# A change to a kernel

A Trainium2 kernel in Tile for eight cores. Each change is traced through the code before it is run; then its result is given, and at the end why.

## The inputs

From the reference program:

~~~python
kernel_name = 'mk_vit_tower_d1_tok_img512_r4_fbbe28'
~~~

The reference program's inputs, by name, type and shape, before any split over the cores:

~~~text
x: bfloat16 [8, 1, 128, 128]
L0_tok_W1_w: bfloat16 [128, 256]
L0_tok_W1_b: bfloat16 [128]
L0_tok_W1_sw: bfloat16 [128, 256]
L0_tok_W1_sb: bfloat16 [128]
L0_tok_W2_w: bfloat16 [128, 256]
L0_tok_W2_b: bfloat16 [128]
L0_tok_W2_sw: bfloat16 [128, 256]
L0_tok_W2_sb: bfloat16 [128]
L0_tok_W3_w: bfloat16 [128, 128]
L0_tok_W3_b: bfloat16 [128]
L0_tok_eps_in1: bfloat16 [256]
L0_tok_eps_out1: bfloat16 [128]
L0_tok_eps_in2: bfloat16 [256]
L0_tok_eps_out2: bfloat16 [128]
L0_attn_Wqkv: bfloat16 [384, 128]
L0_attn_bqkv: bfloat16 [384]
L0_attn_Wproj: bfloat16 [128, 128]
L0_attn_bproj: bfloat16 [128]
L0_ffn_ln_g: bfloat16 [128]
L0_ffn_ln_b: bfloat16 [128]
L0_ffn_wg_group: bfloat16 [128, 4]
L0_ffn_wg_inner: bfloat16 [4, 128, 8]
L0_ffn_W1: bfloat16 [4, 8, 128, 512]
L0_ffn_b1: bfloat16 [4, 8, 512]
L0_ffn_W2: bfloat16 [4, 8, 512, 128]
L0_ffn_b2: bfloat16 [4, 8, 128]
L0_ffn_gln_g: bfloat16 [4, 128]
L0_ffn_gln_b: bfloat16 [4, 128]
~~~

## The kernel

This version passes the check below. Lines that stand in the diff are not repeated here, as marked.

~~~python
import math
import ml_dtypes
import numpy as np
from concourse import bass, mybir
BF = mybir.dt.bfloat16
F32 = mybir.dt.float32
A = mybir.ActivationFunctionType
OP = mybir.AluOpType
AX = mybir.AxisListType
EPS = 1e-5
EPS2 = EPS * EPS / (1 + EPS)
def input_shard_spec():
    g = ("core_a", "core_b")
    return {
        "x": (("core_a", "core_b", "hbm"), None, None, None),
        "L0_ffn_W1": (g, "hbm", None, None),
        "L0_ffn_W2": (g, "hbm", None, None),
        "L0_ffn_b1": (g, "hbm", None),
        "L0_ffn_b2": (g, "hbm", None),
    }
def _hilo(a):
    hi = a.astype(ml_dtypes.bfloat16)
    lo = (a - hi.astype(np.float64)).astype(ml_dtypes.bfloat16)
    return hi, lo
def _consts():
    bf = ml_dtypes.bfloat16
    perm = np.zeros((128, 128))
    for i in range(64):
        perm[2 * i, 2 * i + 1] = -1.0
        perm[2 * i + 1, 2 * i] = 1.0
    pos = np.arange(64, dtype=np.float64)[:, None]
    div = np.exp(np.arange(0, 128, 2, dtype=np.float64) * (-math.log(10000.0) / 128))
    pe = np.stack([np.sin(pos * div), np.cos(pos * div)], -1).reshape(64, 128)
    h1, l1 = _hilo((pe - pe.mean(1, keepdims=True)).T)
    h2, l2 = _hilo(pe)
    c1 = np.concatenate([perm.T.astype(bf), h1, l1, np.concatenate([h2, l2], 0)], 1).astype(bf)
    fr = 1.0 / 10000.0 ** (np.arange(0, 16, 2, dtype=np.float64) / 16)
    th = np.outer(np.arange(64, dtype=np.float64), fr)
    idx = (np.arange(128) % 16) // 2
    m0 = np.arange(128) % 32 < 16
    cf = np.zeros((128, 132), np.float32)
    cf[:, 0:64] = np.cos(th)[:, idx].T
    cf[:, 64:128] = np.sin(th)[:, idx].T
    cf[:, 128] = 0.25 * m0
    cf[:, 129] = 0.25 * ~m0
    cf[:, 130] = np.where(m0, math.log(0.25), -200.0)
    cf[:, 131] = np.where(m0, -200.0, math.log(0.25))
    return c1, cf, np.eye(40, 32).astype(bf)
def kernel(tc, ins, outs):
    nc = tc.nc
    T, V, S, G, SP = nc.tensor, nc.vector, nc.scalar, nc.gpsimd, nc.sync
    out = outs[0]
    c1_d, cf_d, sel_d = [nc.inline_tensor(a, name=n) for a, n in zip(_consts(), ("c1", "cf", "sel"))]
    i_ = lambda n: ins["L0_" + n]
    col = lambda d: d.rearrange("(c p) -> p c", p=128)
    with (
        tc.manual_schedule(),
        tc.sbuf_pool(name="sb", bufs=1) as pool,
        tc.psum_pool(name="ps", bufs=1) as pp,
    ):
        def sb(shape, dt, name):
            return pool.tile(shape, dt, name=name)
        def mm(o, l, r, start=True, stop=True, **k):
            return T.matmul(o, l, r, start=start, stop=stop, **k)
        bc = lambda ap, n: ap.to_broadcast([128, n])
        zall = sb([128, 8, 64], BF, "zall")
# ... lines 67 to 81 stand in the diff
        cf = sb([128, 132], F32, "cf")
        w1 = sb([128, 256], BF, "w1")
        w2 = sb([128, 256], BF, "w2")
        sw1 = sb([128, 256], BF, "sw1")
        sw2 = sb([128, 256], BF, "sw2")
        eps = sb([128, 6], BF, "eps")
        bb = sb([128, 2], BF, "bb")
        sbb = sb([128, 2], BF, "sbb")
        w3 = sb([128, 128], BF, "w3")
        wqkv = sb([128, 3, 128], BF, "wqkv")
        wproj = sb([128, 128], BF, "wproj")
        bcols = sb([128, 5], BF, "bcols")
        wgi = sb([128, 4, 8], BF, "wgi")
        wgg = sb([128, 4], BF, "wgg")
        lng = sb([128, 2], BF, "lng")
        glng = sb([128, 4], BF, "glng")
        glnb = sb([40, 128], BF, "glnb")
        fw1 = sb([128, 4, 512], BF, "fw1")
        fw2 = sb([128, 4, 4, 128], BF, "fw2")
        fb1 = sb([128, 4, 4], BF, "fb1")
# ... lines 102 to 123 stand in the diff
        ld(lng[:, 1:2], col(i_("ffn_ln_b")))
        ld(wgi[:], i_("ffn_wg_inner").rearrange("g d e -> d g e"))
        ld(wgg[:], i_("ffn_wg_group")[:, :])
        ld(fw1[:], i_("ffn_W1").rearrange("a b d h -> d (a b) h"))
        ld(fb1[:], i_("ffn_b1").rearrange("a b (p c) -> p (a b) c", c=4))
        ld(fw2[:], i_("ffn_W2").rearrange("a b (p c) d -> p (a b) c d", c=4))
        ld(fb2[:], i_("ffn_b2").rearrange("a b d -> d (a b)"))
        ld(glng[:], i_("ffn_gln_g").rearrange("g d -> d g"))
        V.memset(glnb[:], 0.0)
# ... lines 133 to 147 stand in the diff
        V.memset(epsc[:, 2:3], 2.0**-60)
        epsr = sb([1, 2], F32, "epsr")
        V.memset(epsr[:, 0:1], EPS2)
# ... lines 151 to 156 stand in the diff
        V.memset(browb[:], 0.0)
        V.memset(browb[:, 36:40], -1e30)
        gwall = sb([128, 40], F32, "gwall")
        V.memset(gwall[:], 0.0)
        vblk = sb([128, 640], BF, "vblk")
        oblk = sb([128, 640], BF, "oblk")
        V.memset(vblk[:], 0.0)
        V.memset(oblk[:], 0.0)
        def blk(tl, s2):
            v = tl[s2 * 64 : s2 * 64 + 64, :].rearrange("p (a x) -> p a x", x=320)[:, :, s2 * 32 : s2 * 32 + 288]
            return v.rearrange("p a (t y) -> p a t y", y=144)[:, :, :, 0:16]
        for s2 in range(2):
            V.memset(blk(oblk, s2), 1.0)
        V.tensor_scalar(out=cen, in0=eye, scalar1=-1.0 / 128, scalar2=None, op0=OP.add)
        eye2 = sb([128, 64], BF, "eye2")
# ... lines 172 to 279 stand in the diff
        V.tensor_tensor(out=km[:], in0=rot[:, 1, :], in1=rsm[:, 2, :], op=OP.mult)
# ... lines 281 to 333 stand in the diff
        rz = sb([128, 64], F32, "rz")
# ... lines 335 to 380 stand in the diff
            sems=7,
        ) as cc:
            inc = cc.remote_dma_broadcast_einops(zall[:], zT[:], remote_sem=cc.sems[0], repeat="R p f -> S p R f")
            cc.wait_inc(cc.sems[0], inc, acquire=[zall[:]])
            lg = sb([64, 5, 8], F32, "lg")
            lgf = lg[:].rearrange("p a b -> p (a b)")
            V.scalar_tensor_tensor(
                out=lgf[:, 0:32], in0=plr[:, 0:32], scalar=rn[:, 0:1], in1=browb[:, 0:32], op0=OP.mult, op1=OP.add
            )
# ... lines 390 to 396 stand in the diff
                    mm(pb1[:, e, c : c + 1], w1v[:, e, c, :], lng[:, 1:2])
            dm(6)
            m8 = sb([64, 5, 8], F32, "m8")
            for i in range(5):
                V.max(out=m8[:, i, :], in_=lg[:, i, :])
            dl = sb([64, 45], F32, "dl")
            V.tensor_tensor(
                out=dl[:, 0:40].rearrange("p (a b) -> p a b", a=5), in0=lg[:], in1=m8[:, :, 0:1].to_broadcast([64, 5, 8]),
                op=OP.subtract,
            )
            V.tensor_tensor(out=dl[:, 40:45], in0=m8[:, :, 1], in1=m8[:, :, 0], op=OP.subtract)
            ex = sb([64, 45], F32, "ex")
            S.activation(ex[:], dl[:], A.Exp)
            mk = sb([64, 5, 8], F32, "mk")
            V.tensor_tensor(out=mk[:], in0=lg[:], in1=m8[:, :, 1:2].to_broadcast([64, 5, 8]), op=OP.is_ge)
            fb1f = sb([128, 4, 4], F32, "fb1f")
            V.tensor_tensor(out=fb1f[:], in0=pb1, in1=fb1[:], op=OP.add)
            fb2f = sb([128, 4], F32, "fb2f")
            V.tensor_copy(fb2f[:], fb2[:])
            glngf = sb([128, 4], F32, "glngf")
            V.tensor_copy(glngf[:], glng[:])
            sm = sb([64, 5], F32, "sm")
            V.tensor_scalar(out=sm[:], in0=ex[:, 40:45], scalar1=1.0, scalar2=None, op0=OP.add)
            V.tensor_tensor(out=mk[:], in0=ex[:, 0:40].rearrange("p (a b) -> p a b", a=5), in1=mk[:], op=OP.mult)
            V.reciprocal(out=sm[:], in_=sm[:])
            wt = sb([64, 5, 8], BF, "wt")
            V.tensor_tensor(out=wt[:], in0=mk[:], in1=sm[:].unsqueeze(2).to_broadcast([64, 5, 8]), op=OP.mult)
            zf = zall[:].rearrange("p a b -> p (a b)")
# ... lines 425 to 438 stand in the diff
                else:
                    V.tensor_scalar(
# ... lines 441 to 456 stand in the diff
                    recs[e][:], se[:], remote_sem=cc.sems[2 + e], rearrange="R p S f -> S p R f"
                )
                cc.wait_inc(cc.sems[2 + e], inc, acquire=[recs[e][:]])
# ... lines 460 to 466 stand in the diff
            inc = cc.remote_dma_broadcast_einops(wall[:], wtT[:], remote_sem=cc.sems[1], repeat="R p f -> S p R f")
            cc.wait_inc(cc.sems[1], inc, acquire=[wall[:]])
            up(0, 3, False)
            up(1, 0, True)
            up(1, 1, False)
            up(1, 2, True)
            up(1, 3, False)
            down(0)
            up(2, 0, True)
            gates(0)
            up(2, 1, False)
            up(2, 2, True)
            send(0)
            down(1)
            up(2, 3, False)
            gates(1)
            up(3, 0, True)
            send(1)
            down(2)
            up(3, 1, False)
            gates(2)
            up(3, 2, True)
            send(2)
# ... lines 490 to 503 stand in the diff
                for h in range(2):
                    mm(py, cen, recs[e][:, h::2, :], start=False, stop=e == 3 and h == 1)
            sq3 = sb([128, 4, 64], BF, "sq3")
# ... lines 507 to 513 stand in the diff
            S.activation(r3[:], pv3, A.Ln, bias=epsc[:, 0:1])
            S.activation(r3[:], r3[:], A.Exp, scale=-0.5)
            tg = sb([128, 4, 64], BF, "tg")
            V.tensor_tensor(out=tg[:], in0=yg[:], in1=r3[:], op=OP.mult)
            for g in range(4):
                mm(res, tg[:, g, :], eye, start=False, stop=g == 3)
            fin = sb([64, 128], BF, "fin")
            V.scalar_tensor_tensor(out=fin[:], in0=fr[:], scalar=rn[:, 1:2], in1=res, op0=OP.mult, op1=OP.add)
# ... lines 522 to 524 stand in the diff
~~~

## The check

Each version is built for the chip and then run in the instruction-level simulator with its race detector on. The run must end, and the outputs must be finite and agree with the reference within bounds. A version can fail by a data race, a semaphore race, a deadlock, NaN or inf, wrong values, a read of memory that it has not written, or a refusal by the build. The simulator fills memory that was never written with NaN and refuses most reads of bytes that still belong to an earlier tile. Tile gives a tile its slot at its first write; tiles of one tag take their slots in the order in which the code first writes them, while other ready work may be reordered; a deadlock over slots is found when the kernel is built.

## Change 1, to the kernel above

~~~diff
--- before.py
+++ after.py
@@ -67,15 +67,11 @@
         wall = sb([40, 8, 64], BF, "wall")
         recs = [sb([128, 8, 64], BF, f"rec{e}") for e in range(4)]
         every = sb([64, 8, 128], BF, "every")
-        P0 = pp.tile([128, 512], F32, name="P0")
-        P1 = pp.tile([128, 512], F32, name="P1")
-        P2 = pp.tile([128, 512], F32, name="P2")
-        PS = pp.tile([128, 4, 512], F32, name="PS")
-        P7 = pp.tile([128, 512], F32, name="P7")
-        P3, P4, P5, P6 = (PS[:, k, :] for k in range(4))
-        P7 = P7[:]
-        hct = P0[:, 0:64]
-        res = P1[0:64, 0:128]
+        hct_ = pp.tile([128, 512], F32, name="hct")
+        res_ = pp.tile([128, 512], F32, name="res")
+        hct, res = hct_[:, 0:64], res_[0:64, 0:128]
+        def bank(pl, name, tag, bufs):
+            return pl.tile([128, 512], F32, name=name, tag=tag, bufs=bufs)
         xt = sb([8, 8, 256], BF, "xt")
         cc1 = sb([128, 640], BF, "cc1")
         cen, eye = cc1[:, 0:128], cc1[:, 128:256]
@@ -102,22 +98,30 @@
         fb2 = sb([128, 4], BF, "fb2")
         selt = sb([40, 4], BF, "selt")
         S.preload_act_table_set("natural_log_exp_and_others")
-        G.dma_start(out=eps[:, 4:5], in_=col(i_("tok_eps_out1")))
-        G.dma_start(out=eps[:, 5:6], in_=col(i_("tok_eps_out2")))
+        onesb = sb([128, 128], BF, "onesb")
+        V.memset(onesb[:], 1.0)
+        G.affine_select(
+            out=eye, in_=onesb[:], pattern=[[-1, 128]], compare_op=OP.is_equal, fill=0.0, base=0, channel_multiplier=1
+        )
+        G.dma_start(out=eps[:, 0:2], in_=col(i_("tok_eps_in1")))
+        G.dma_start(out=eps[:, 2:4], in_=col(i_("tok_eps_in2")))
+        for k in range(2):
+            G.dma_start(out=sbb[:, k : k + 1], in_=col(i_(f"tok_W{k + 1}_sb")))
+            G.dma_start(out=bb[:, k : k + 1], in_=col(i_(f"tok_W{k + 1}_b")))
+        G.dma_start(out=cc1[:, 256:640], in_=c1_d[:, :])
+        G.dma_start(out=bcols[:, 0:1], in_=col(i_("tok_W3_b")))
+        G.dma_start(out=bcols[:, 1:4], in_=col(i_("attn_bqkv")))
         ld = lambda o, i: SP.dma_start(out=o, in_=i)
-        ld(eps[:, 0:2], col(i_("tok_eps_in1")))
-        ld(eps[:, 2:4], col(i_("tok_eps_in2")))
+        ld(eps[:, 4:5], col(i_("tok_eps_out1")))
+        ld(eps[:, 5:6], col(i_("tok_eps_out2")))
         ld(xt[:].rearrange("b a (r c) -> b (a r) c", c=16), ins["x"][0, 0].rearrange("h (b c) -> b h c", c=16))
         ld(w1[:], i_("tok_W1_w")[:, :])
         ld(sw1[:], i_("tok_W1_sw")[:, :])
         ld(w2[:], i_("tok_W2_w")[:, :])
         ld(sw2[:], i_("tok_W2_sw")[:, :])
         ld(w3[:], i_("tok_W3_w")[:, :])
-        ld(bcols[:, 0:1], col(i_("tok_W3_b")))
         ld(wqkv[:], i_("attn_Wqkv").rearrange("(t p) c -> p t c", p=128))
-        ld(cc1[:, 256:640], c1_d[:, :])
         ld(cf[:], cf_d[:, :])
-        ld(bcols[:, 1:4], col(i_("attn_bqkv")))
         ld(wproj[:], i_("attn_Wproj")[:, :])
         ld(bcols[:, 4:5], col(i_("attn_bproj")))
         ld(lng[:, 0:1], col(i_("ffn_ln_g")))
@@ -133,15 +137,6 @@
         ld(glnb[32:36, :], i_("ffn_gln_b")[:, :])
         pid = SP.partition_id()
         ld(selt[:], sel_d[:, bass.ds(pid * 4, 4)])
-        onesb = sb([128, 128], BF, "onesb")
-        V.memset(onesb[:], 1.0)
-        G.affine_select(
-            out=eye, in_=onesb[:], pattern=[[-1, 128]], compare_op=OP.is_equal, fill=0.0, base=0, channel_multiplier=1
-        )
-        for k, n in enumerate(("tok_W1_b", "tok_W2_b")):
-            G.dma_start(out=bb[:, k : k + 1], in_=col(i_(n)))
-        for k, n in enumerate(("tok_W1_sb", "tok_W2_sb")):
-            G.dma_start(out=sbb[:, k : k + 1], in_=col(i_(n)))
         epsc = sb([128, 3], F32, "epsc")
         V.memset(epsc[:, 0:1], EPS)
         V.memset(epsc[:, 1:2], EPS2)
@@ -151,6 +146,8 @@
         V.memset(epsr[:, 1:2], EPS)
         onef = sb([1, 64], F32, "onef")
         V.memset(onef[:], 1.0)
+        onesn = sb([128, 64], BF, "onesn")
+        V.memset(onesn[:], -1.0)
         onesd = sb([128, 128], BF, "onesd")
         V.memset(onesd[:], 1.0 / 128)
         browb = sb([64, 40], F32, "browb")
@@ -172,108 +169,136 @@
         V.tensor_tensor(out=eye2[:], in0=eye[:, 0:64], in1=eye[:, 64:128], op=OP.add)
         eyef = sb([128, 128], F32, "eyef")
         V.tensor_copy(eyef[:], eye)
+        dms = []
         def dm(n):
             for _ in range(n):
-                mm(P2[:, 0:128], eye, eye)
-        dm(18)
+                mm(res_[:, 128:256], eye, eye, start=not dms, skip_group_check=True)
+                dms.append(1)
+        pxy_cm = tc.psum_pool(name="pxy", bufs=1)
+        pxy = pxy_cm.__enter__()
+        xb = lambda n: bank(pxy, n, "x", 1)
+        yb = lambda n: bank(pxy, n, "y", 1)
+        pa_cm = tc.psum_pool(name="pa", bufs=1)
+        pa = pa_cm.__enter__()
+        dm(19)
         ab = sb([128, 6], F32, "ab")
-        V.scalar_tensor_tensor(out=ab[:], in0=eps[:], scalar=-1.0, in1=eps[:], op0=OP.mult, op1=OP.max)
-        S.activation(ab[:], ab[:], A.Ln, bias=epsc[:, 2:3])
-        S.activation(ab[:], ab[:], A.Exp, scale=-0.5)
-        S.preload_act_table_set("mish")
         fe = sb([128, 6], F32, "fe")
-        V.tensor_tensor(out=fe[:], in0=ab[:], in1=eps[:], op=OP.mult)
+        def noise(lo, hi):
+            V.scalar_tensor_tensor(
+                out=ab[:, lo:hi], in0=eps[:, lo:hi], scalar=-1.0, in1=eps[:, lo:hi], op0=OP.mult, op1=OP.max
+            )
+            S.activation(ab[:, lo:hi], ab[:, lo:hi], A.Ln, bias=epsc[:, 2:3])
+            S.activation(ab[:, lo:hi], ab[:, lo:hi], A.Exp, scale=-0.5)
+            V.tensor_tensor(out=fe[:, lo:hi], in0=ab[:, lo:hi], in1=eps[:, lo:hi], op=OP.mult)
+        noise(4, 6)
         deo = sb([128, 2, 128], BF, "deo")
         V.tensor_scalar(out=deo[:, 0, :], in0=eye, scalar1=fe[:, 4:5], scalar2=None, op0=OP.mult)
-        px = P7[:, 0:128].rearrange("p (c t) -> p c t", c=2)
+        V.tensor_scalar(out=deo[:, 1, :], in0=eye, scalar1=fe[:, 5:6], scalar2=None, op0=OP.mult)
+        px_ = xb("px")
+        px = px_[:, 0:128].rearrange("p (c t) -> p c t", c=2)
         for c in range(2):
             for k in range(8):
                 mm(px[:, c, k * 8 : k * 8 + 8], xt[:, k, c * 128 : (c + 1) * 128], eye[:8, :8])
         xT = sb([128, 2, 64], BF, "xT")
         V.tensor_copy(xT[:], px)
-        V.tensor_scalar(out=deo[:, 1, :], in0=eye, scalar1=fe[:, 5:6], scalar2=None, op0=OP.mult)
+        noise(0, 4)
+        S.preload_act_table_set("mish")
         wT = sb([128, 2, 2, 2, 128], BF, "wT")
-        def tr(dst, m, r):
-            d = dst[:, 0:256].rearrange("p (c h) -> p c h", c=2)
-            for c in range(2):
-                mm(d[:, c, :], m[:, c * 128 : (c + 1) * 128], r)
-            return d
-        a = tr(P3, w1, eye)
-        V.tensor_copy(wT[:, 0, 0], a)
-        dm(3)
-        a = tr(P4, sw1, deo[:, 0, :])
-        for c in range(2):
-            V.tensor_scalar(out=wT[:, 0, 1, c], in0=a[:, c, :], scalar1=fe[:, c : c + 1], scalar2=None, op0=OP.mult)
-        dm(1)
-        a = tr(P5, w2, eye)
-        S.activation(wT[:, 1, 0], a, A.Copy)
-        dm(1)
-        a = tr(P6, sw2, deo[:, 1, :])
-        for c in range(2):
-            S.activation(wT[:, 1, 1, c], a[:, c, :], A.Copy, scale=fe[:, 2 + c : 3 + c])
+        pgs = []
+        for j, (w, sw) in enumerate(((w1, sw1), (w2, sw2))):
+            for k, (m, rh) in enumerate(((w, eye), (sw, deo[:, j, :]))):
+                d = bank(pa, f"pw{j}{k}", "w", 4)[:, 0:256].rearrange("p (c h) -> p c h", c=2)
+                for c in range(2):
+                    mm(d[:, c, :], m[:, c * 128 : (c + 1) * 128], rh)
+                if k == 0:
+                    V.tensor_copy(wT[:, j, 0], d)
+                else:
+                    V.tensor_tensor(
+                        out=wT[:, j, 1], in0=d, in1=fe[:, 2 * j : 2 * j + 2].unsqueeze(2).to_broadcast([128, 2, 128]),
+                        op=OP.mult,
+                    )
+                if j == 0:
+                    dm(1)
         bn = sb([128, 2], F32, "bn")
-        V.tensor_tensor(out=bn[:], in0=fe[:, 4:6], in1=sbb[:], op=OP.mult)
-        V.tensor_tensor(out=bn[:], in0=bn[:], in1=bb[:], op=OP.add)
-        pg = P7[:, 128:256].rearrange("p (j t) -> p j t", j=2)
         for j in range(2):
+            V.scalar_tensor_tensor(
+                out=bn[:, j : j + 1], in0=sbb[:, j : j + 1], scalar=fe[:, 4 + j : 5 + j], in1=bb[:, j : j + 1],
+                op0=OP.mult, op1=OP.add,
+            )
+        for j in range(2):
+            g_ = (yb("pg0") if j == 0 else bank(pa, "pg1", "w", 4))[:, 0:64]
             for k in range(2):
                 for c in range(2):
-                    mm(pg[:, j, :], wT[:, j, k, c, :], xT[:, c, :], start=k + c == 0, stop=k + c == 2)
+                    mm(g_, wT[:, j, k, c, :], xT[:, c, :], start=k + c == 0, stop=k + c == 2)
+            pgs.append(g_)
         gate = sb([128, 64], F32, "gate")
-        S.activation(gate[:], pg[:, 0, :], A.Mish, bias=bn[:, 0:1])
+        S.activation(gate[:], pgs[0], A.Mish, bias=bn[:, 0:1])
         S.preload_act_table_set("natural_log_exp_and_others")
-        mm(P3[:, 0:256], w3[:], cc1[:, 0:256])
+        p3 = bank(pa, "p3", "w", 4)
+        mm(p3[:, 0:256], w3[:], cc1[:, 0:256])
         w3T = sb([128, 2, 128], BF, "w3T")
-        V.tensor_copy(w3T[:].rearrange("p a b -> p (a b)"), P3[:, 0:256])
+        V.tensor_copy(w3T[:].rearrange("p a b -> p (a b)"), p3[:, 0:256])
         mm(hct, eye, cc1[:, 384:448], stop=False)
         mm(hct, eye, cc1[:, 448:512], start=False, stop=False)
         mm(hct, cen, bc(bcols[:, 0:1], 64), start=False, stop=False)
         wqT = sb([128, 5, 128], BF, "wqT")
-        mm(P4[:, 0:256], wqkv[:, 0, :], cc1[:, 128:384])
-        mm(P5[:, 0:256], wqkv[:, 1, :], cc1[:, 128:384])
-        mm(P6[:, 0:128], wqkv[:, 2, :], eye)
+        pq = [bank(pa, f"pq{t}", "w", 4) for t in range(2)]
+        mm(pq[0][:, 0:256], wqkv[:, 0, :], cc1[:, 128:384])
+        mm(pq[1][:, 0:256], wqkv[:, 1, :], cc1[:, 128:384])
         xi = sb([128, 64], BF, "xi")
-        V.scalar_tensor_tensor(out=xi[:], in0=pg[:, 1, :], scalar=bn[:, 1:2], in1=gate[:], op0=OP.add, op1=OP.mult)
+        V.scalar_tensor_tensor(out=xi[:], in0=pgs[1], scalar=bn[:, 1:2], in1=gate[:], op0=OP.add, op1=OP.mult)
         mm(hct, w3T[:, 0, :], xi[:], start=False)
-        V.tensor_copy(wqT[:, 0:2, :].rearrange("p a b -> p (a b)"), P4[:, 0:256])
+        V.tensor_copy(wqT[:, 0:2, :].rearrange("p a b -> p (a b)"), pq[0][:, 0:256])
+        pb = xb("pb")[:, 0:4].rearrange("p (a b) -> p a b", a=2)
+        for ty in range(2):
+            mm(pb[:, ty, :], cc1[:, 128 + ty * 128 : 256 + ty * 128], bcols[:, 1:3])
+        pbm = sb([128, 3, 2], F32, "pbm")
+        S.activation(pbm[:, 2, :], pb[:, :, 1], A.Copy)
+        for t in range(2):
+            S.activation(pbm[:, t, :], pb[:, :, 0], A.Copy, scale=cf[:, 128 + t : 129 + t])
         hs = sb([128, 64], BF, "hs")
         V.tensor_copy(hs[:], hct)
         sq = sb([128, 64], BF, "sq")
         V.tensor_tensor(out=sq[:], in0=hs[:], in1=hs[:], op=OP.mult)
-        V.tensor_copy(wqT[:, 2:4, :].rearrange("p a b -> p (a b)"), P5[:, 0:256])
-        pv = P7[:, 256:320]
+        V.tensor_copy(wqT[:, 2:4, :].rearrange("p a b -> p (a b)"), pq[1][:, 0:256])
+        rbq = sb([128, 2, 64], BF, "rbq")
+        rbt = sb([128, 2, 2, 64], F32, "rbt")
+        for t in range(2):
+            for k in range(2):
+                G.tensor_scalar(
+                    out=rbt[:, t, k, :], in0=cf[:, k * 64 : k * 64 + 64], scalar1=pbm[:, t, k : k + 1], scalar2=None,
+                    op0=OP.mult,
+                )
+        G.tensor_tensor(out=rbq[:], in0=rbt[:, :, 0, :], in1=rbt[:, :, 1, :], op=OP.add)
+        pa_cm.__exit__(None, None, None)
+        pb_cm = tc.psum_pool(name="pb", bufs=1, reuse_waits="tile")
+        pbp = pb_cm.__enter__()
+        PS = pbp.tile([128, 4, 512], F32, name="PS")
+        pv = xb("pv")[:, 0:64]
         mm(pv, onesd[:], sq[:])
-        pqk = P3[:, 0:256].rearrange("p (a b t) -> p a b t", a=2, b=2)
+        pqk_ = yb("pqk")
+        pqk = pqk_[:, 0:256].rearrange("p (a b t) -> p a b t", a=2, b=2)
         for qk in range(2):
             for ty in range(2):
                 mm(pqk[:, ty, qk, :], wqT[:, 2 * qk + ty, :], hs[:])
-        S.activation(wqT[:, 4, :], P6[:, 0:128], A.Copy)
+        dm(4)
         lnv = sb([128, 64], F32, "lnv")
         rsm = sb([128, 3, 64], F32, "rsm")
         S.activation(lnv[:], pv, A.Ln, bias=epsc[:, 0:1])
         S.activation(rsm[:, 2, :], lnv[:], A.Exp, scale=-0.5)
         for t in range(2):
             S.activation(rsm[:, t, :], lnv[:], A.Exp, scale=-0.5, bias=cf[:, 130 + t : 131 + t])
-        pb = P7[:, 320:324].rearrange("p (a b) -> p a b", a=2)
-        for ty in range(2):
-            mm(pb[:, ty, :], cc1[:, 128 + ty * 128 : 256 + ty * 128], bcols[:, 1:3])
-        pbm = sb([128, 3, 2], F32, "pbm")
-        for t in range(2):
-            V.tensor_scalar(out=pbm[:, t, :], in0=pb[:, :, 0], scalar1=cf[:, 128 + t : 129 + t], scalar2=None, op0=OP.mult)
-        V.tensor_copy(pbm[:, 2, :], pb[:, :, 1])
         rt = sb([128, 2, 2, 64], F32, "rt")
         cs = cf[:, 0:128].rearrange("p (a b) -> p a b", a=2)
         V.tensor_tensor(out=rt[:], in0=pqk, in1=cs.unsqueeze(2).to_broadcast([128, 2, 2, 64]), op=OP.mult)
+        rbk0 = sb([128, 64], F32, "rbk0")
+        rbk = sb([128, 64], F32, "rbk")
+        V.tensor_scalar(out=rbk0[:], in0=cf[:, 0:64], scalar1=pbm[:, 2, 0:1], scalar2=None, op0=OP.mult)
         rot = sb([128, 2, 64], F32, "rot")
         V.tensor_tensor(out=rot[:], in0=rt[:, 0], in1=rt[:, 1], op=OP.add)
-        rb0 = sb([128, 3, 64], F32, "rb0")
-        rb = sb([128, 3, 64], BF, "rb")
-        def rbias(i):
-            V.tensor_scalar(out=rb0[:, i, :], in0=cf[:, 0:64], scalar1=pbm[:, i, 0:1], scalar2=None, op0=OP.mult)
-            V.scalar_tensor_tensor(
-                out=rb[:, i, :], in0=cf[:, 64:128], scalar=pbm[:, i, 1:2], in1=rb0[:, i, :], op0=OP.mult, op1=OP.add
-            )
-        rbias(2)
+        V.scalar_tensor_tensor(
+            out=rbk[:], in0=cf[:, 64:128], scalar=pbm[:, 2, 1:2], in1=rbk0[:], op0=OP.mult, op1=OP.add
+        )
         km = sb([128, 64], F32, "km")
         kr = sb([128, 64], BF, "kr")
         qm = sb([128, 2, 64], BF, "qm")
@@ -281,53 +306,66 @@
         V.tensor_tensor(
             out=qm[:], in0=rot[:, 0, :].unsqueeze(1).to_broadcast([128, 2, 64]), in1=rsm[:, 0:2, :], op=OP.mult
         )
-        V.tensor_tensor(out=kr[:], in0=km[:], in1=rb[:, 2, :], op=OP.add)
-        rbias(0)
-        rbias(1)
+        V.tensor_tensor(out=kr[:], in0=km[:], in1=rbk[:], op=OP.add)
         qmf = qm[:].rearrange("p a b -> p (a b)")
-        rbq = rb[:, 0:2, :].rearrange("p a b -> p (a b)")
-        dm(4)
+        rbqf = rbq[:].rearrange("p a b -> p (a b)")
+        dm(8)
         pn = lambda s: PS[:, s, 0:64]
         pt = lambda s: PS[(s % 2) * 64 : (s % 2) * 64 + 64, s, 128:256]
         rows = lambda s: slice(32 * s, 32 * s + 32)
         for s in range(4):
             mm(pn(s), qmf[rows(s), :], kr[rows(s), :], stop=False, tile_position=(32 * s, 0))
         for s in range(4):
-            mm(pn(s), rbq[rows(s), :], kr[rows(s), :], start=False, tile_position=(32 * s, 0))
+            mm(pn(s), rbqf[rows(s), :], kr[rows(s), :], start=False, tile_position=(32 * s, 0))
         aT = sb([128, 2, 64], BF, "aT")
         V.tensor_tensor(
             out=aT[:], in0=hs[:].unsqueeze(1).to_broadcast([128, 2, 64]),
             in1=rsm[:, 2, :].unsqueeze(1).to_broadcast([128, 2, 64]), op=OP.mult,
         )
-        mx = sb([128, 4], F32, "mx")
+        pwv = xb("pwv")
+        mm(pwv[:, 0:128], wqkv[:, 2, :], eye)
+        pw = yb("pw")
+        mm(pw[:, 0:256], wproj[:], cc1[:, 0:256])
+        mm(pw[0:64, 256:288], bc(lng[:, 1:2], 64), wgi[:].rearrange("p a b -> p (a b)"))
+        S.activation(wqT[:, 4, :], pwv[:, 0:128], A.Copy)
+        wpT = sb([128, 2, 128], BF, "wpT")
+        S.activation(wpT[:].rearrange("p a b -> p (a b)"), pw[:, 0:256], A.Copy)
+        S.activation(browb[:, 0:32], pw[0:64, 256:288], A.Copy)
+        mx = sb([128, 4], BF, "mx")
         V.reduce_max(out=mx[:], in_=PS[:, :, 0:64], axis=AX.X)
+        pvv = xb("pvv")
+        mm(pvv[:, 0:128], aT[:].rearrange("p a b -> p (a b)"), wqT[:, 4, :])
+        for s2 in range(2):
+            src = pvv[s2 * 64 : s2 * 64 + 64, 0:128].rearrange("p (a x t d) -> p a x t d", a=2, x=2, t=2)[:, :, s2]
+            S.activation(blk(vblk, s2), src, A.Copy)
+        mm(hct, cen, bc(bcols[:, 4:5], 64), start=False, stop=False, skip_group_check=True)
+        mm(hct, wpT[:, 0, :], bc(bcols[:, 3:4], 64), start=False, stop=False, skip_group_check=True)
+        dm(4)
         for s in range(4):
             mm(pt(s), kr[rows(s), :], qmf[rows(s), :], stop=False, tile_position=(32 * s, 64 * (s % 2)))
         for s in range(4):
-            mm(pt(s), kr[rows(s), :], rbq[rows(s), :], start=False, stop=False, tile_position=(32 * s, 64 * (s % 2)))
-        nmx = sb([128, 4], F32, "nmx")
-        V.tensor_scalar(out=nmx[:], in0=mx[:], scalar1=-1.0, scalar2=None, op0=OP.mult)
+            mm(pt(s), kr[rows(s), :], rbqf[rows(s), :], start=False, stop=False, tile_position=(32 * s, 64 * (s % 2)))
         dmx = sb([128, 4, 128], BF, "dmx")
+        V.tensor_tensor(
+            out=dmx[:], in0=eye.unsqueeze(1).to_broadcast([128, 4, 128]), in1=mx[:].unsqueeze(2).to_broadcast([128, 4, 128]),
+            op=OP.mult,
+        )
+        dm(4)
         for s in range(4):
-            V.tensor_scalar(out=dmx[:, s, :], in0=eye, scalar1=nmx[:, s : s + 1], scalar2=None, op0=OP.mult)
-        mm(P7[:, 384:512], aT[:].rearrange("p a b -> p (a b)"), wqT[:, 4, :])
-        for s2 in range(2):
-            src = P7[s2 * 64 : s2 * 64 + 64, 384:512].rearrange("p (a x t d) -> p a x t d", a=2, x=2, t=2)[:, :, s2]
-            S.activation(blk(vblk, s2), src, A.Copy)
-        for s in range(4):
-            mm(pt(s), onesb[:, 0:64], dmx[:, s, :], start=False, tile_position=(0, 64 * (s % 2)))
-        mm(P2[:, 128:384], wproj[:], cc1[:, 0:256])
+            mm(pt(s), onesn[:], dmx[:, s, :], start=False, tile_position=(0, 64 * (s % 2)))
         pT = sb([128, 2, 2, 64], BF, "pT")
         for s2 in range(2):
             S.activation(
                 pT[s2 * 64 : s2 * 64 + 64].rearrange("p a t q -> p a (t q)"),
                 PS[s2 * 64 : s2 * 64 + 64, s2::2, 128:256], A.Exp,
             )
-        wpT = sb([128, 2, 128], BF, "wpT")
-        V.tensor_copy(wpT[:].rearrange("p a b -> p (a b)"), P2[:, 128:384])
-        mm(hct, cen, bc(bcols[:, 4:5], 64), start=False, stop=False, skip_group_check=True)
-        mm(hct, wpT[:, 0, :], bc(bcols[:, 3:4], 64), start=False, stop=False, skip_group_check=True)
-        po = P7[:, 0:128].rearrange("p (k q) -> p k q", k=2)
+        mm(res, eye2[:], cc1[:, 512:640], stop=False)
+        for b in (0, 4):
+            mm(res, bc(bcols[:, b : b + 1], 64), eye, start=False, stop=False)
+        mm(res, bc(bcols[:, 3:4], 64), wpT[:, 1, :], start=False, stop=False)
+        mm(res, xi[:], w3T[:, 1, :], start=False, stop=False)
+        po_ = yb("po")
+        po = po_[:, 0:128].rearrange("p (k q) -> p k q", k=2)
         for k, bl in ((1, oblk), (0, vblk)):
             for j in range(4):
                 mm(po[:, k, :], bl[:, j * 128 : (j + 1) * 128], pT[:, j // 2, j % 2, :], start=j == 0, stop=j == 3)
@@ -335,46 +373,46 @@
         V.reciprocal(out=rz[:], in_=po[:, 1, :])
         oT = sb([128, 64], BF, "oT")
         V.tensor_tensor(out=oT[:], in0=po[:, 0, :], in1=rz[:], op=OP.mult)
-        mm(res, eye2[:], cc1[:, 512:640], stop=False)
-        for b in (0, 4):
-            mm(res, bc(bcols[:, b : b + 1], 64), eye, start=False, stop=False)
-        mm(res, bc(bcols[:, 3:4], 64), wpT[:, 1, :], start=False, stop=False)
-        mm(res, xi[:], w3T[:, 1, :], start=False, stop=False)
-        mm(P2[0:64, 384:416], bc(lng[:, 1:2], 64), wgi[:].rearrange("p a b -> p (a b)"))
+        dm(6)
         mm(hct, wpT[:, 0, :], oT[:], start=False, skip_group_check=True)
         mm(res, oT[:], wpT[:, 1, :], start=False, stop=False)
         gsc = sb([128, 1], F32, "gsc")
         V.tensor_scalar(out=gsc[:], in0=lng[:, 0:1], scalar1=(1 + EPS) ** -0.5, scalar2=None, op0=OP.mult)
+        V.tensor_copy(gwall[:, 32:36], wgg[:])
         V.tensor_scalar(
             out=gwall[:, 0:32], in0=wgi[:].rearrange("p a b -> p (a b)"), scalar1=gsc[:], scalar2=None, op0=OP.mult
         )
-        V.tensor_copy(gwall[:, 32:36], wgg[:])
-        V.tensor_copy(browb[:, 0:32], P2[0:64, 384:416])
-        pvn = P0[0:64, 128:130]
+        pb_cm.__exit__(None, None, None)
+        pxy_cm.__exit__(None, None, None)
+        pc_cm = tc.psum_pool(name="pc", bufs=1, reuse_waits="tile")
+        pc = pc_cm.__enter__()
+        hbank = lambda n: bank(pc, n, "h", 3)
+        ybank = lambda n: bank(pc, n, "y", 3)
+        pvn = ybank("pvn")[0:64, 0:2]
         mm(pvn, onef[:], epsr[:], stop=False)
         sq2 = sb([128, 64], BF, "sq2")
         S.activation(sq2[:], hct, A.Square)
         hs2 = sb([128, 64], F32, "hs2")
         V.tensor_copy(hs2[:], hct)
-        pv2 = P7[:, 128:192]
-        dm(3)
+        pv2 = ybank("pv2")[:, 0:64]
+        dm(4)
         mm(pv2, onesd[:], sq2[:])
         mm(pvn, sq2[:], onesd[:, 0:2], start=False)
         r2 = sb([128, 64], F32, "r2")
         rn = sb([64, 2], F32, "rn")
         S.activation(r2[:], pv2, A.Ln, bias=epsc[:, 1:2])
+        S.activation(rn[:], pvn, A.Ln)
         S.activation(r2[:], r2[:], A.Exp, scale=-0.5)
-        S.activation(rn[:], pvn, A.Ln)
         S.activation(rn[:], rn[:], A.Exp, scale=-0.5)
+        plr = ybank("plr")[0:64, 0:40]
+        mm(plr, hs2[:], gwall[:])
+        pfr = hbank("pfr")[0:64, 0:128]
+        mm(pfr, hs2[:], eyef[:])
         zT = sb([128, 64], BF, "zT")
         V.scalar_tensor_tensor(out=zT[:], in0=hs2[:], scalar=gsc[:], in1=r2[:], op0=OP.mult, op1=OP.mult)
-        plr = P0[0:64, 192:232]
-        mm(plr, hs2[:], gwall[:])
-        mm(P3[0:64, 0:128], hs2[:], eyef[:])
         fr = sb([64, 128], F32, "fr")
-        S.activation(fr[:], P3[0:64, 0:128], A.Copy)
-        G.tensor_copy(sb([128, 2], F32, "fence0")[:], bb[:])
-        G.tensor_copy(sb([128, 2], F32, "fence1")[:], sbb[:])
+        S.activation(fr[:], pfr, A.Copy)
+        G.tensor_copy(sb([128, 2], F32, "fence0")[:], bcols[:, 1:3])
         with tc.collective(
             replica_groups=[list(range(8))],
             shared_outs=[zall[:], wall[:], every[:]] + [r[:] for r in recs],
@@ -390,7 +428,7 @@
             V.scalar_tensor_tensor(
                 out=lgf[:, 32:40], in0=plr[:, 32:40], scalar=rn[:, 1:2], in1=browb[:, 32:40], op0=OP.mult, op1=OP.add
             )
-            pb1 = P7[:, 200:216].rearrange("p (e c) -> p e c", e=4)
+            pb1 = hbank("pb1")[:, 0:16].rearrange("p (e c) -> p e c", e=4)
             w1v = fw1[:].rearrange("p e (h c) -> p e c h", c=4)
             for e in range(4):
                 for c in range(4):
@@ -425,14 +463,9 @@
             wf = wall[:].rearrange("p a b -> p (a b)")
             iwb = sb([128, 4, 512], BF, "iwb")
             hb = [[sb([128, 512], BF, f"h{e}_{c}") for c in range(4)] for e in range(4)]
-            hbank = [P3, P4, P5]
-            ybank = [P2[:], P6, P7, P2[:]]
-            cnt = [0]
-            def nxt():
-                cnt[0] += 1
-                return hbank[(cnt[0] - 1) % 3]
+            ys = {}
             def up(e, c, on_act):
-                ph = nxt()
+                ph = hbank(f"ph{e}{c}")[:]
                 mm(ph, w1v[:, e, c, :], zf)
                 if on_act:
                     S.activation(hb[e][c][:], ph, A.Relu, bias=fb1f[:, e, c : c + 1])
@@ -441,16 +474,17 @@
                         out=hb[e][c][:], in0=ph, scalar1=fb1f[:, e, c : c + 1], scalar2=0.0, op0=OP.add, op1=OP.max
                     )
             def down(e):
+                ys[e] = ybank(f"py{e}")[:]
                 for c in range(4):
-                    mm(ybank[e], fw2[:, e, c, :], hb[e][c][:], start=c == 0, stop=c == 3)
+                    mm(ys[e], fw2[:, e, c, :], hb[e][c][:], start=c == 0, stop=c == 3)
             def gates(e):
-                pi = nxt()
+                pi = hbank(f"pi{e}")[:]
                 mm(pi, selt[:, e : e + 1].to_broadcast([40, 128]), wf)
                 S.activation(iwb[:, e, :], pi, A.Copy)
             def send(e):
                 se = sb([128, 8, 64], BF, f"se{e}")
                 V.scalar_tensor_tensor(
-                    out=se[:].rearrange("p a b -> p (a b)"), in0=ybank[e], scalar=fb2f[:, e : e + 1], in1=iwb[:, e, :],
+                    out=se[:].rearrange("p a b -> p (a b)"), in0=ys[e], scalar=fb2f[:, e : e + 1], in1=iwb[:, e, :],
                     op0=OP.add, op1=OP.mult,
                 )
                 inc = cc.remote_dma_broadcast_einops(
@@ -460,7 +494,7 @@
             up(0, 0, True)
             up(0, 1, True)
             up(0, 2, True)
-            pwt = P0[0:40, 256:320]
+            pwt = ybank("pwt")[0:40, 0:64]
             mm(pwt, wt[:].rearrange("p a b -> p (a b)"), eye[:64, :64])
             wtT = sb([40, 64], BF, "wtT")
             V.tensor_copy(wtT[:], pwt)
@@ -490,14 +524,14 @@
             up(3, 3, False)
             gates(3)
             down(3)
-            pgb = P0[:, 256:512].rearrange("p (g t) -> p g t", g=4)
+            pgb = hbank("pgb")[:, 0:256].rearrange("p (g t) -> p g t", g=4)
             gwb = sb([128, 4, 64], F32, "gwb")
             for g in range(4):
                 mm(pgb[:, g, :], eye[0:40, 32 + g : 33 + g].to_broadcast([40, 128]), wtT[:])
             for g in range(4):
                 S.activation(gwb[:, g, :], pgb[:, g, :], A.Copy, scale=glngf[:, g : g + 1])
             send(3)
-            py = P3[:, 0:256].rearrange("p (g t) -> p g t", g=4)
+            py = hbank("pyc")[:, 0:256].rearrange("p (g t) -> p g t", g=4)
             mm(py, cen, zT[:].unsqueeze(1).to_broadcast([128, 4, 64]), stop=False)
             mm(py, cen, bc(lng[:, 1:2], 256), start=False, stop=False)
             for e in range(4):
@@ -507,7 +541,7 @@
             S.activation(sq3[:], py, A.Square)
             yg = sb([128, 4, 64], F32, "yg")
             V.tensor_tensor(out=yg[:], in0=py, in1=gwb[:], op=OP.mult)
-            pv3 = P4[:, 0:256].rearrange("p (g t) -> p g t", g=4)
+            pv3 = hbank("pv3")[:, 0:256].rearrange("p (g t) -> p g t", g=4)
             mm(res, wtT[:], glnb[:], start=False, stop=False)
             mm(pv3, onesd[:], sq3[:])
             r3 = sb([128, 4, 64], F32, "r3")
@@ -522,3 +556,4 @@
             inc = cc.remote_dma_broadcast_einops(every[:], fin[:], remote_sem=cc.sems[6], repeat="R p f -> S p R f")
             cc.wait_inc(cc.sems[6], inc, acquire=[every[:]])
             SP.dma_start(out=out.rearrange("b t d -> t b d"), in_=every[:])
+        pc_cm.__exit__(None, None, None)
~~~

### Trace

1. Hunks in order.
 - PSUM: P0 to P7 become `hct_` and `res_` (one bank each) plus `bank()` tiles with tags.
 - Loads: eps, cc1 and bcols move between the G and SP queues; the `onesb`/`affine_select` block moves up.
 - `onesn` (-1) is added.
 - `dm` now writes `res_[:, 128:256]`. Pools `pxy` (x, y), `pa` (w, 4), `pb` (PS) are opened; noise is split; wT, pg, p3, pq take tagged banks.
 - The rotary bias for q goes to G (`rbt`, `rbq`); k keeps V (`rbk`).
 - Attention: `mx` becomes BF, `dmx` one op, pwv/pw/pvv/po tagged, res and hct terms moved up.
 - `pc` (h 3, y 3) replaces the rotation lists; the fences change.

2. Banks. Permanent: hct and res, 2. pxy: 2. pa: 4. Total 8. After `pa_cm.__exit__`, PS takes 4: again 8. After pb and pxy exit, pc takes 3 + 3 beside 2: 8. Exits are pa, pb, pxy, pc, always the innermost. Space fits exactly.

3. Tag w, 4 slots, in write order: pw00 s0, pw01 s1, pw10 s2, pw11 s3, pg1 s0, p3 s1, pq0 s2, pq1 s3. Is any old tile read after its slot is rewritten? Each pw is read by V in its own trip, before the pg loops. pg1's last read is `xi`, and nothing later takes s0. p3 is read into w3T, pq0 and pq1 into wqT, all before pa exits. V evacuates pw01 before PE needs s1 for p3, and none of those V ops waits on p3. No cycle.

4. Tag x, one slot: px, pb, pv, pwv, pvv. Last reads: xT copy; three pbm activations; the `lnv` Ln; `wqT[:, 4, :]` copy; vblk activations. Each is written before the next tile's matmul. Tag y: pg0 (Mish), pqk (rt), pw (wpT, browb), po (rz, oT). pw's reads on S precede po. On S, the pwv copy waits only for PE work that comes earlier than pvv. The rotation closes without a loop of waits.

5. Tag y in pc: pvn 0, pv2 1, plr 2, pwt 1, py0 0, py1 2, py2 1, py3 0. py0 is read by `send(0)`, ahead of `down(3)`; plr is read into lg before `down(1)`; pwt into wtT before py2. Tag h: pfr 0, pb1 1, ph00 2, ph01 0, and so on, each evacuated inside its own `up` or `gates`. The last three are pgb, pyc, pv3: three distinct slots, so pyc stays live for sq3 and yg while pv3 is written. Every `ys[e]` is set in `down(e)` before `send(e)`.

6. The dummies in the res bank. The first has `start=True` (`dms` empty), the rest `start=False`, so later dummies add into columns 128:256: finite, never read. Do they damage res? `mm(res, eye2[:], ..., stop=False)` is the next start in that bank; the Trainium skill's PSUM page says such a start clears bits over the bank in the written quadrants. That clears 0-63 and overwrites res. Afterwards `dm(6)`, `dm(4)`, `dm(6)` run without start, so they clear nothing, and they touch disjoint columns. The bits set are per column, so res columns 0:128 stay correct. A start in every dummy would have cost res its sum, and `not dms` prevents that.

7. Group checking: `dm` has stop=True between res matmuls whose group is open, with `skip_group_check=True`. Does that stop make `mm(res, oT[:], ..., start=False, stop=False)` look groupless? The flag takes the dummies out of the check; whether it also leaves the group's state alone is not printed. In hardware, stop has no effect. This remains a small open risk.

8. hct: the bcols-4 and bcols-3 terms are added earlier. Could they enter hs? `V.tensor_copy(hs[:], hct)` stands ahead of them and the tile dependency orders it. hct is next read for sq2/hs2, after the oT term. The sum is unchanged. wpT is filled by S before its first use.

9. Noise: `noise(4, 6)` fills fe 4:6 before deo; `noise(0, 4)` fills the rest before wT's in1. All Ln/Exp precede `preload_act_table_set("mish")`, and the reload follows Mish. in1 `fe[:, 2*j : 2*j+2]` gives c = 0,1 for j = 0 and 2,3 for j = 1, the old scales. One PSUM input per V op holds here, since fe is SBUF; likewise `xi` has pgs[1] only and bn none.

10. G work: rbt[t,k] = cf[k block] × pbm[t,k]; the sum over k is cos·pbm0 + sin·pbm1, the old formula. Operands cf, pbm, rbt, rbq are all SBUF, as GpSimd requires, because S moved pb out of PSUM first. Every instruction covers all 128 partitions starting at 0, so each core reads only its own sixteen.

11. Max: the old code gave ones × (-mx); the new gives (-1) × mx in dmx. dmx was bf16 already, so rounding mx to bf16 first yields the same value. Would the build object to a bf16 reduction output? A maximum selects and does not accumulate, so a low-precision accumulation check has no sum to guard. Shapes: eye [128,1→4,128] and mx [128,4,1→128] agree; onesn [128,64] gives 64 output partitions as onesb[:, 0:64] did. PT groups start with kr×qmf and end on onesn.

12. Loads: cc1[:, 256:640] has 384 columns = 128+64+64+128 of c1. eps 0:2 and 2:4 take the 256-long vectors, 4 and 5 the 128-long ones; bcols columns 0, 1:4, 4 are each loaded once. `affine_select` writes eye after the V memset of onesb. `lng`, `wgi` loads still precede pw. pw's second start, at 256:288, follows the finished 0:256 group and clears bits only, not data.

13. Fences: formerly G read bb and sbb before the collective; now it reads bcols[:, 1:3], the last of nine G loads. Are other G loads left unobserved? Every consumer of eps, bb, sbb, cc1 gets its own wait from Tile. The old fences also left the two eps loads unread by G, so complete observation was no condition. The collective's first data send, that of `zall`, depends on zT, downstream of all those consumers.

14. pvn: the K=1 matmul opens it in its own bank, the sq2 term closes it, and then Ln reads it. pfr and plr are read after their matmuls. PS's row-tile matmuls keep one bank per s, so different row tiles do not share a bank.

15. No fault follows from the printed lines. The riskiest new access is the dummy stream inside the res bank, closed by `start=not dms` together with the disjoint columns 128:256. The remaining doubts are the group bookkeeping and the reduced fence. The forecast is a pass.

Verdict before the run: it passes the check (chance of passing: 77 in 100).

### Result

The version passed the check.

## Why change 1 passed

A near version deadlocked:

~~~text
concourse.bass_interp.DeadlockException: Deadlock detected!
Core 0, ins I-334, BassTilePoolBoundary (release boundary of pool pa) from kernel.py::272 deadlocked waiting for instruction I-388, InstActivation from kernel.py::324 to complete in instruction I-334
Core 0, ins I-334, BassTilePoolBoundary (release boundary of pool pa) from kernel.py::272 deadlocked waiting for instruction I-391, InstActivation from kernel.py::327 to complete in instruction I-334
Core 0, ins I-334, BassTilePoolBoundary (release boundary of pool pa) from kernel.py::272 deadlocked waiting for instruction I-390, InstActivation from kernel.py::326 to complete in instruction I-334
[cut]
~~~

From that version to this one (the hunks that bear on the fault; 5 others are left out):

~~~diff
--- before.py
+++ after.py
@@ -170,7 +170,13 @@
         eyef = sb([128, 128], F32, "eyef")
         V.tensor_copy(eyef[:], eye)
+        dms = []
         def dm(n):
             for _ in range(n):
-                mm(res_[:, 128:256], eye, eye)
+                mm(res_[:, 128:256], eye, eye, start=not dms, skip_group_check=True)
+                dms.append(1)
+        pxy_cm = tc.psum_pool(name="pxy", bufs=1)
+        pxy = pxy_cm.__enter__()
+        xb = lambda n: bank(pxy, n, "x", 1)
+        yb = lambda n: bank(pxy, n, "y", 1)
         pa_cm = tc.psum_pool(name="pa", bufs=1)
         pa = pa_cm.__enter__()
@@ -237,19 +243,14 @@
         mm(hct, cen, bc(bcols[:, 0:1], 64), start=False, stop=False)
         wqT = sb([128, 5, 128], BF, "wqT")
-        pq = [bank(pa, f"pq{t}", "w", 6) for t in range(3)]
+        pq = [bank(pa, f"pq{t}", "w", 4) for t in range(2)]
         mm(pq[0][:, 0:256], wqkv[:, 0, :], cc1[:, 128:384])
         mm(pq[1][:, 0:256], wqkv[:, 1, :], cc1[:, 128:384])
-        mm(pq[2][:, 0:128], wqkv[:, 2, :], eye)
         xi = sb([128, 64], BF, "xi")
         V.scalar_tensor_tensor(out=xi[:], in0=pgs[1], scalar=bn[:, 1:2], in1=gate[:], op0=OP.add, op1=OP.mult)
         mm(hct, w3T[:, 0, :], xi[:], start=False)
         V.tensor_copy(wqT[:, 0:2, :].rearrange("p a b -> p (a b)"), pq[0][:, 0:256])
-        pb = bank(pa, "pb", "w", 6)[:, 0:4].rearrange("p (a b) -> p a b", a=2)
+        pb = xb("pb")[:, 0:4].rearrange("p (a b) -> p a b", a=2)
         for ty in range(2):
             mm(pb[:, ty, :], cc1[:, 128 + ty * 128 : 256 + ty * 128], bcols[:, 1:3])
-        pw = bank(pa, "pw", "w", 6)
-        mm(pw[:, 0:256], wproj[:], cc1[:, 0:256])
-        pbr = bank(pa, "pbr", "w", 6)
-        mm(pbr[0:64, 0:32], bc(lng[:, 1:2], 64), wgi[:].rearrange("p a b -> p (a b)"))
         pbm = sb([128, 3, 2], F32, "pbm")
         S.activation(pbm[:, 2, :], pb[:, :, 1], A.Copy)
@@ -274,7 +275,7 @@
         pbp = pb_cm.__enter__()
         PS = pbp.tile([128, 4, 512], F32, name="PS")
-        pv = bank(pbp, "pv", "x", 1)[:, 0:64]
+        pv = xb("pv")[:, 0:64]
         mm(pv, onesd[:], sq[:])
-        pqk_ = bank(pbp, "pqk", "y", 1)
+        pqk_ = yb("pqk")
         pqk = pqk_[:, 0:256].rearrange("p (a b t) -> p a b t", a=2, b=2)
         for qk in range(2):
@@ -322,11 +323,16 @@
             in1=rsm[:, 2, :].unsqueeze(1).to_broadcast([128, 2, 64]), op=OP.mult,
         )
-        S.activation(wqT[:, 4, :], pq[2][:, 0:128], A.Copy)
+        pwv = xb("pwv")
+        mm(pwv[:, 0:128], wqkv[:, 2, :], eye)
+        pw = yb("pw")
+        mm(pw[:, 0:256], wproj[:], cc1[:, 0:256])
+        mm(pw[0:64, 256:288], bc(lng[:, 1:2], 64), wgi[:].rearrange("p a b -> p (a b)"))
+        S.activation(wqT[:, 4, :], pwv[:, 0:128], A.Copy)
         wpT = sb([128, 2, 128], BF, "wpT")
         S.activation(wpT[:].rearrange("p a b -> p (a b)"), pw[:, 0:256], A.Copy)
-        S.activation(browb[:, 0:32], pbr[0:64, 0:32], A.Copy)
+        S.activation(browb[:, 0:32], pw[0:64, 256:288], A.Copy)
         mx = sb([128, 4], BF, "mx")
         V.reduce_max(out=mx[:], in_=PS[:, :, 0:64], axis=AX.X)
-        pvv = bank(pbp, "pvv", "x", 1)
+        pvv = xb("pvv")
         mm(pvv[:, 0:128], aT[:].rearrange("p a b -> p (a b)"), wqT[:, 4, :])
         for s2 in range(2):
@@ -378,4 +384,5 @@
         )
         pb_cm.__exit__(None, None, None)
+        pxy_cm.__exit__(None, None, None)
         pc_cm = tc.psum_pool(name="pc", bufs=1, reuse_waits="tile")
         pc = pc_cm.__enter__()
~~~

The place most easily broken is `pa_cm.__exit__(None, None, None)`, because the pools opened after it reuse its PSUM banks. Every read of a `pa` tile now precedes it; the last is `V.tensor_copy(wqT[:, 2:4, :]..., pq[1][:, 0:256])`.

The near version held `pq[2]`, `pw` and `pbr` in `pa`, yet read them below that exit: `S.activation(wqT[:, 4, :], pq[2][:, 0:128], A.Copy)` and the copies into `wpT` and `browb`. The message has the release boundary of `pa` waiting for three InstActivation, I-388, I-390 and I-391, which fit those three copies. The deciding rule comes from the message: the boundary waits for readers of the pool's tiles even when they are written below the exit. The return leg is cut; likely the boundary holds back `pv`, whose Ln stands ahead of those copies on S.

Now `pwv` and `pw` are tiles of `pxy`, opened before `pa` and exited after `pb`, and written and read after `pa`'s exit. With `pa` at 4 banks, `pxy` at 2 and `hct_`, `res_` at 2, the total is 8; `PS` then takes `pa`'s 4.

The near `dm` also started a group in the `res` bank on each call, which would clear the open sum's bits by the PSUM page. The run does not show it, since the deadlock came first; `start=not dms` avoids it.

The trace in hindsight. The forecast was right. Step 3 decided it: p3, pq0 and pq1 are read "all before pa exits"; step 2's nested exits and step 4's `pxy` reads complete it, though none names the boundary's wait as the rule.

Step 14 is false in "different row tiles do not share a bank": for s = 1 to 3, `pt(s)` is written at row position 32*s by `kr` and at row 0 over 128 rows by `onesn`, in one bank.

Step 13's "downstream of all those consumers" is too wide: `mm(res, eye2[:], cc1[:, 512:640], stop=False)` reads a G load and feeds `res`, so `zT` does not depend on it by data. The load itself is still observed, because the `hct` terms read `cc1[:, 384:512]` from the same DMA.

Recounted and correct: 8 banks, the w, x and h rotations, the 384 columns, the nine G loads.

Step 7 left the group bookkeeping open; the result settles that the check accepts it. It likewise settles step 13's reduced fence for the check. Neither settles a chip.

To carry over. When fixed PSUM banks become nested tile pools, list every read of each pool's tiles and check that it stands before that pool's exit; where `tc.manual_schedule()` fixes the engine's order, a tile read later, behind work on its engine that waits for that pool's release, deadlocks, and a pool that outlives it is a cure.
